# A change to a kernel

A Trainium2 kernel in raw Bass. Each change is traced through the code before it is run; then its result is given, and at the end why.

## The inputs

The reference program's inputs, by name, type and shape:

~~~text
L0_attn_x: float32 [8, 256, 256]
L0_attn_Wq: float32 [256, 2048]
L0_attn_Wk: float32 [256, 512]
L0_attn_Wv: float32 [256, 512]
L0_attn_Wo: float32 [2048, 256]
L0_attn_gq: float32 [128]
L0_attn_gk: float32 [128]
L0_ffn_gate_w: float32 [8, 256]
L0_ffn_w1: float32 [8, 176, 256]
L0_ffn_w2: float32 [8, 256, 176]
L0_ffn_w3: float32 [8, 176, 256]
L0_ffn_sw1: float32 [176, 256]
L0_ffn_sw2: float32 [256, 176]
L0_ffn_sw3: float32 [176, 256]
L0_ffn_expert_bias: float32 [8]
L0_c: float32 [8, 256]
L0_wmod: float32 [256, 1536]
L1_attn_w_q: float32 [128, 256]
L1_attn_w_k: float32 [128, 256]
L1_attn_w_v: float32 [128, 256]
L1_attn_w_o: float32 [256, 128]
L1_attn_gate: float32 [1]
L1_attn_M: float32 [128, 128]
L1_attn_z: float32 [128]
L1_ffn_norm_w: float32 [256]
L1_ffn_gate_w: float32 [16, 256]
L1_ffn_gate_b: float32 [16]
L1_ffn_w1: float32 [16, 512, 256]
L1_ffn_b1: float32 [16, 512]
L1_ffn_w2: float32 [16, 256, 256]
L1_ffn_b2: float32 [16, 256]
L1_c: float32 [8, 256]
L1_wmod: float32 [256, 1536]
~~~

## The kernel

This version passes the check below. Parts that the changes do not touch are left out, as marked.

~~~python
import numpy as np
import concourse.bass as bass
from concourse import mybir
from contextlib import ExitStack
ALU = mybir.AluOpType
ACT = mybir.ActivationFunctionType
AXX = mybir.AxisListType.X
F32 = mybir.dt.float32
BF16 = mybir.dt.bfloat16
U32 = mybir.dt.uint32
I32 = mybir.dt.int32
NB, NT, NU = 8, 16, 128
# ... lines 13 to 18 left out
SIGNAL = {
    stage: name
    for name, stages in {
        "kv_on_pe": "k_mm v_mm k_t", "kv_on_dve": "k_var k_n k_out", "kv_on_act": "k_sq v_out",
        "rsqrt_on_pool": "ln_rs k_rs q_rs f_rs", "norm_on_dve": "ln_var ln_x",
# ... lines 24 to 27 left out
        "gain_on_pool": "f_gain f_x",
        "set_on_act": "silu_t gate_t", "set_on_dve": "b1_one gate zrow ones_v", "set_on_pool": "zeros zrow_0",
        "count_on_pe": "n_mm n_pre n_sel", "count_on_dve": "n_blk n_tab n_bi",
        "block_on_pe": "x_t h_mm y_mm", "block_on_act": "w_in x_out e_tanh", "block_on_dve": "e_a e_b e_g e_act y_out",
        "b2_on_pe": "g_t g_mm", "b2_on_dve": "g_add",
        "lin_on_pe": "qk_mm vv_mm ls_mm num o1_t wo1", "lin_on_dve": "el_min el_out ls_mask den o1", "lin_on_act": "el_exp vv_out o1_out",
        "res_on_dve": "res",
    }.items()
    for stage in stages.split()
}
ENGINE = {
# ... lines 39 to 45 stand in the diff
               "s_act .72 s_x .88 d_act .7 k_var .18 k_n .7 k_out .75 q_out .7 q_var .9 s_max .84 s_rec .18 res 1.7 el_min .7 el_out .7 ls_mask .56 den .65 o1 .7",
        "POOL": "y_add 1.6 tok .3 zeros .3 w0_in 1.6 zrow_0 .5 ln_rs .75 k_rs 1.05 q_rs 1.05 f_rs .75 q_sq 1.08 f_mul 1.3 f_add 1.3 f_gain 1.1 f_x 1.15 f_send 1.2",
        "SP": "clear 2.0 w12 1.0 xb 1.2 w2x 1.2 store .1 bc .1 mod_store .1 acc_zero 2.8 zrow_store 2.0",
    }.items()
    for stage, weight in zip(stages.split()[::2], stages.split()[1::2])
}
HOP, LANDING = 0.2, {"bc": 5.0, "mod_store": 4.0, "clear": 14.0, "w12": 11.0, "xb": 3.2, "w2x": 3.5, "y_add": 4.0, "f_send": 3.0, "store": 4.0}
LANDED = {"x0": 4.5, "cT": 4.0, "wmA": 6.0, "wk": 10.0, "wv": 11.5, "wq": 17.0, "wo": 24.0, "x": 30.0, "wmB": 45.0, "wm1": 50.0, "sw": 55.0, "small1": 55.0, "tables": 20.0, "w0": 60.0}
class Once:
    def __init__(self, eng):
        self.eng, self.passed = eng, {}
    def wait_ge(self, sem, value):
        if self.passed.get(sem.name, 0) < value:
            self.passed[sem.name] = value
            self.eng.wait_ge(sem, value)
class Chain:
    def __init__(self, sem):
        self.sem, self.n = sem, 0
    def up(self):
        self.n += 1
        return 1
class Plan:
# ... lines 68 to 72 left out
    def add(self, stage, *key, slot=0, by=1, bank=None, first=False, last=False):
        k = (stage, *key)
        sem = SIGNAL.get(stage, stage), slot
# ... lines 76 to 81 left out
        if last:
# ... lines 83 to 93 left out
        bank = ask.get("bank")
# ... lines 95 to 108 left out
    def run(self, until=None):
        while self.chains and (until is None or until not in self.end):
# ... lines 111 to 122 left out
            self.add(stage, *key, slot=ask.get("slot", 0), by=ask.get("by", 1), bank=bank, first=ask.get("first", False), last=ask.get("last", False))
            self.clock[self.engine(ask)] = t + weight
            end = self.end[(stage, *key)] = t + weight + LANDING.get(stage, 0)
            if bank is not None:
# ... lines 127 to 130 left out
                if ask.get("last"):
# ... lines 132 to 140 left out
def do(stage, *key, **how):
    return {"do": (stage, *key), **how}
def lay_out():
# ... lines 144 to 148 left out
    def to_h(l, b, *after):
        yield from norm(2 * l, b, *after)
        yield do("ln_x", 2 * l, b, after=[("h_t", l, b - 1)] * (b > 0) + [("res", 1, b - 1)] * (l == 1 and b > 0))
        bk = yield do("h_t", l, b, first=True, after=([("modc_out", 0)] + [("q_mm", 8 * b - 9)] * (b >= 2) if l == 0 else [("modc_out", 1)] + [("vv_mm", b - 1)] * (b > 0)))
        yield do("h_mod", l, b, bank=bk, last=True)
    def keys(b, t):
# ... lines 155 to 158 left out
        yield do("k_n", b, t, bank=bk, last=True, after=[("k_t", b - 1, t)] * (b > 0))
        bk = yield do("k_t", b, t, first=True, after=[("scores", 16 * (b - 1) - 1)] * (b >= 2))
        yield do("k_out", b, t, bank=bk, last=True)
    def values(b, t):
        bk = yield do("v_mm", b, t, first=True, after=[("h_mod", 0, b), ("in", "wv")] + [("pv", 16 * (b - 1) - 1)] * (b >= 2))
        yield do("v_out", b, t, bank=bk, last=True)
# ... lines 165 to 170 left out
    def start():
# ... lines 172 to 174 left out
        yield do("modc_out", 0, bank=bk, last=True)
# ... lines 176 to 182 left out
    def fill():
        yield do("zeros")
        yield do("w0_in", by=0, after=[("in", "wo")])
# ... lines 186 to 196 left out
    def mod_rows(l):
        for n in (1, 2):
            bk = yield do("mod_mm", l, n, first=True, after=[("silu", l), ("in", "wm1" if l else "wmB")])
            yield do("mod_out", l, n, bank=bk, last=True, after=[("mod_store", 0)] * l)
# ... lines 201 to 204 left out
        if l == 1:
            bk = yield do("modc_mm", 1, first=True)
            yield do("modc_out", 1, bank=bk, last=True)
            for b in range(2):
                yield do("bc", 1, b, slot=4 + b, by=16, aside=True)
            p.chain(LATE, no_rows())
        else:
            for b in range(3):
                yield do("bc", 0, b, slot=b, by=16, aside=True)
            yield from mod_rows(1)
    def queries():
        for n in range(NU // 2):
            b = n // 8
            bk = yield do("q_mm", n, first=True, leave=0, after=[("h_mod", 0, b), ("in", "wq")] + [("scores", 2 * n - 3)] * (n >= 2))
            yield do("q_out", n, bank=bk, last=True, after=[("q_sq", n - 1), ("q_t", n - 1)] * (n > 0))
            yield do("q_sq", n, aside=True, after=[("q_var", n - 1)] * (n > 0))
# ... lines 221 to 234 stand in the diff
        yield do("p_tout", u, bank=3 + u % 2, after=[("pv", u - 2)] * (u >= 2))
        yield do("pv", u, bank=3 + u % 2, after=[("v_out", b, 0), ("v_out", b, 1)])
        yield do("o_out", u, bank=3 + u % 2, last=True, after=[("wo", u - 2)] * (u >= 2))
        yield do("wo", u, bank=5, first=(h == 0), after=[("in", "wo")] + [("wo", u - 1)] * (u > 0))
        if h == 0 and b + 1 < NB:
            p.chain(KV, att_kv(b + 1))
        if h == 15:
            yield do("res", 0, b, bank=5, last=True, after=[("bc", 0, b)])
            p.chain(EARLY, ffn0(b))
    def ffn0(b):
        prev = b > 0
# ... lines 246 to 251 left out
        yield do("f_hb", 0, b, bank=bk, last=True, aside=True)
# ... lines 253 to 262 left out
    def shared(b, i):
# ... lines 264 to 266 left out
        yield do("s_act", b, i, bank=bk, last=True)
        bk = yield do("s_t", b, i, first=True)
        yield do("s_at", b, i, bank=bk, last=True)
        bk = yield do("d_y", b, i, first=True, after=[("d_at", b, i, 0), ("d_at", b, i, 1)])
        yield do("s_x", b, i, bank=bk, last=True)
# ... lines 272 to 275 left out
    def dense(b, i, r):
        before = [("d_act", b, 0, 6 + r)] if i else [("d_act", b - 1, 1, 6 + r)] * (b > 0)
        for e in range(r, 8, 2):
# ... lines 279 to 281 left out
            yield do("d_act", b, i, e, bank=bk, last=True)
    def turned(b, i, h):
        was = [("d_y", b, 0)] if i else [("d_y", b - 1, 1)] * (b > 0)
        bk = yield do("d_t", b, i, h, first=True, after=[("d_act", b, i, e) for e in INSIDE[h]] + was)
        yield do("d_at", b, i, h, bank=bk, last=True)
    def lin_attn(b):
        yield from to_h(1, b, ("s_x", b, 0), *[("res", 1, b - 1)] * (b > 0))
        f0 = yield do("qk_mm", b, first=True, aside=True)
        f1 = yield do("vv_mm", b, first=True)
        yield do("el_min", b, bank=f0, after=[("qk_mm", b)])
        yield do("el_exp", b, aside=True)
        yield do("vv_out", b, bank=f1, last=True, after=[("vv_mm", b)])
        yield do("el_out", b, bank=f0, last=True, after=[("el_exp", b)])
        f0 = yield do("ls_mm", b, first=True)
        yield do("ls_mask", b, bank=f0, last=True)
        f = []
        for t in range(2):
            f.append((yield do("num", b, t, first=True, aside=(t == 0))))
        for t in range(2):
            yield do("den", b, t, bank=f[t], after=[("num", b, t)])
        for t in range(2):
            yield do("o1", b, t, bank=f[t], last=True)
        f0 = yield do("o1_t", b, first=True)
        yield do("o1_out", b, bank=f0, last=True)
        f0 = yield do("wo1", b, first=True, after=[("bc", 1, b)])
        yield do("res", 1, b, bank=f0, last=True)
        p.chain(LATE, ffn1(b))
    def ffn1(b):
# ... lines 310 to 320 left out
        yield do("f_ht", 1, b, bank=bk, last=True)
        bk = yield do("f_gate", 1, b, first=True)
        yield do("f_top", 1, b, bank=bk, last=True)
# ... lines 324 to 332 left out
        yield do("f_pos", 1, b, bank=bk, last=True, after=[("f_rank", 1, b)])
# ... lines 334 to 336 left out
    def offsets(b):
        bk = yield do("g_t", b, first=True)
        yield do("g_out", b, bank=bk, last=True, after=[("g_mm", b - 1)] * (b > 0))
        bk = yield do("g_mm", b, first=True)
        yield do("g_add", b, bank=bk, last=True)
# ... lines 342 to 346 left out
    def spread(part):
# ... lines 348 to 352 left out
        yield do("n_bi", part, bank=bk, last=True)
    def last_weights():
        yield do("w12", 0, by=48, aside=True, after=[("pv", NU - 17), ("k_mm", NB - 1, 1), ("v_mm", NB - 1, 0), ("v_mm", NB - 1, 1)])
        yield do("w12", 1, by=32, aside=True, after=[("q_mm", NU // 2 - 1)])
        yield do("w12", 2, by=64, aside=True, after=[("wo", NU - 1)])
    def block(n):
        after = [("n_bi", 0), ("store", PART - 1), ("f_send", 1, PART - 1, 1, 3)] + [("y_out", n - RINGS[0]), ("tok", n - RINGS[0])] * (n >= RINGS[0])
# ... lines 360 to 364 left out
        yield do("x_out", n, bank=1, last=True, late=0, after=[("h_mm", n - 2)] * (n >= 2))
# ... lines 366 to 372 left out
        yield do("y_out", n, bank=4 + n % 2, last=True, after=[("y_add", n - 3)] * (n >= 3))
# ... lines 374 to 376 left out
    def clamp(n):
        yield do("e_b", n, bank=2 + n % 2, last=True, after=[("e_a", n)] + [("y_mm", n - 3)] * (n >= 3))
# ... lines 379 to 381 left out
    def weights_out():
        for n in range(FIRST):
            yield do("w2x", n, slot=n % 4, by=16, aside=True, after=[("n_bi", 0), ("wo", NU - 1)] + [("y_mm", n - 4)] * (n >= 4))
# ... lines 385 to 401 left out
    for n in range(lo - 1, hi + 3):
        if n + 1 < hi:
# ... lines 404 to 406 left out
            p.add("x_out", n + 1, bank=bk, last=True)
        if lo <= n < hi:
# ... lines 409 to 412 left out
            p.add("e_b", n, bank=bk, last=True)
        if lo <= n - 3 < hi:
            p.add("y_out", n - 3, bank=5 + n % 3, last=True)
# ... lines 416 to 429 left out
def build(nc, I, out):
    with ExitStack() as ctx:
        def sb(name, shape, dt=F32):
            return ctx.enter_context(nc.sbuf_tensor(name, shape, dt))
        plan = lay_out()
        sems = {k: ctx.enter_context(nc.semaphore(f"{k[0]}_{k[1]}")) for k in plan.count}
        LOADS = ("x0", "x1", "x2", "x3", "x4", "cT", "wmA", "wmB", "wm1", "ident", "wk", "wv", "wq", "wo", "gqk", "tables", "cb16", "sw", "small1", "bias", "w0")
        L = {k: ctx.enter_context(nc.semaphore(f"in_{k}")) for k in LOADS}
# ... lines 438 to 440 left out
        def done(stage, *key):
            slot, n = plan.value[(stage, *key)]
            return sems[slot], n
        def mine(stage, *key):
            return sems[plan.value[(stage, *key)][0]]
        bank = [ctx.enter_context(nc.psum_tensor(f"bank{i}", [128, 512], F32)) for i in range(8)]
# ... lines 447 to 450 left out
        RB = sb("RB", [128, 12608])
        X = sb("X", [128, NT, 256])
        BC = sb("BC", [128, 6, 1024])
        SC = sb("SC", [128, 10392])
        RC = RB[:, 5504:12608]
# ... lines 456 to 460 left out
        wo1 = RC[:, 6848:7104]
# ... lines 462 to 476 left out
        P = RB[:, 0:1536].rearrange("p (r n) -> p r n", r=4)
# ... lines 478 to 500 left out
        sact = sc(F0 + 1536, 704).rearrange("p (r n) -> p r n", r=2)
        actT = SC[0:88, F0 + 2240:F0 + 2752].rearrange("p (r c n) -> p r c n", r=2, c=2)
        hhB = sc(F0 + 2752, 256).bitcast(BF16).rearrange("p (t c n) -> p t c n", t=2, c=2)
        dt = sc(F0 + 3008, 352).rearrange("p (r n) -> p r n", r=2)
        dact = sc(F0 + 3360, 704).bitcast(BF16)
        dactT = sc(F0 + 4064, 704).bitcast(BF16).rearrange("p (c n) -> p c n", c=11)
        nw_ = free[:, 0:400], sc(F1, 400)
        h1, s1T, xnL = pair(sc(LA, 512)), pair(sc(LA + 1024, 512)), pair(sc(LA + 2178, 512))
        e1 = sc(LA + 512, 512)
        V1, A1 = pair(sc(LA + 1536, 258)), sc(LA + 1794, 384)
        o1b, O1T = pair(e1[:, 0:256]), e1[:, 256:512]
# ... lines 512 to 519 stand in the diff
        iotaE = sb("iotaE", [128, 16])
        baseE = sb("baseE", [128, 16])
        ecol = sb("ecol", [16, 4])
        iotaB = sb("iotaB", [16, 80])
        tokid = sb("tokid", [128, 17], U32)
        rowB = sb("rowB", [1, 80])
        gqk = sb("gqk", [128, 3])
        modT = sb("modT", [128, 2, 4, 8])
        ebias = sb("ebias", [128, 8])
        gw1 = sb("gw1", [128, 2, 16])
        gb1 = sb("gb1", [128, 16])
# ... lines 531 to 550 left out
        qs = sb("qs", [128, 2, 8])
        sm = sb("sm", [128, 4, 8])
# ... lines 553 to 569 left out
        def row(l, b, a):
            return BC[:, (b % 3, 4 + b % 2)[l], a:a + 256].unsqueeze(1).broadcast_to([128, 2, 256])
# ... lines 572 to 602 left out
        def _(sp):
# ... lines 604 to 610 left out
            sp.dma_start(Wo, I["L0_attn_Wo"].rearrange("(h p) n -> p h n", p=128)).then_inc(L["wo"], 16)
# ... lines 612 to 618 left out
            sp.dma_start(wo1, I["wo1"]).then_inc(L["small1"], 16)
# ... lines 620 to 622 left out
            sp.dma_start(gb1[:, :], I["L1_ffn_gate_b"].rearrange("(a n) -> a n", a=1).broadcast_to([128, 16])).then_inc(L["small1"], 16)
            sp.dma_start(nw[:, :], I["nw"]).then_inc(L["small1"], 16)
            sp.dma_start(b1[:, :, :].rearrange("p j e -> p (j e)"), I["b1"]).then_inc(L["bias"], 16)
            sp.dma_start(b2[:, :], I["L1_ffn_b2"]).then_inc(L["bias"], 16)
            sp.dma_start(Mz[:, 0:128], I["L1_attn_M"]).then_inc(L["small1"], 16)
            sp.dma_start(Mz[:, 128:129], I["L1_attn_z"].rearrange("(p a) -> p a", a=1)).then_inc(L["small1"], 16)
            sp.dma_start(gat[:, 0:1], I["L1_attn_gate"].rearrange("(a n) -> a n", a=1).broadcast_to([128, 1])).then_inc(L["small1"], 16)
# ... lines 630 to 632 left out
            def bc(l, b):
# ... lines 634 to 645 left out
                sp.dma_start(BC[:, (b % 3, 4 + b % 2)[l], :], modD[l][b:b + 1, 512:1536].broadcast_to([128, 1024])).then_inc(mine("bc", l, b), 16)
            def acc_zero():
                on.wait_ge(*done("zeros"))
                sp.dma_start(accD.rearrange("(a p) n -> p a n", p=128), zz.unsqueeze(1).broadcast_to([128, 16, 256])).then_inc(mine("acc_zero"), 16)
# ... lines 650 to 652 left out
            def clear(j):
                on.wait_ge(*done("zrow"))
                to_rows = xsD[128:128 + 16 * REG, :].rearrange("(e a p) n -> a p e n", e=16, p=128)
                sp.dma_start(to_rows[j], zt.unsqueeze(1).broadcast_to([128, 16, ROW])).then_inc(mine("clear", j), 16)
            def xb(n):
# ... lines 658 to 668 left out
                else:
# ... lines 670 to 674 left out
                    on.wait_ge(*done("wo1", NB - 1))
# ... lines 676 to 680 left out
            def w2x(n):
                on.wait_ge(*done("n_bi", n >= FIRST))
                on.wait_ge(*done("wo", NU - 1))
# ... lines 684 to 687 left out
            def w12(i):
                if i == 0:
                    on.wait_ge(*done("pv", NU - 17))
# ... lines 691 to 694 left out
                elif i == 1:
                    on.wait_ge(*done("q_mm", NU // 2 - 1))
                    parts = ((0, 4), (14, 15))
                else:
                    on.wait_ge(*done("wo", NU - 1))
# ... lines 700 to 713 left out
        def _(pe):
# ... lines 715 to 783 left out
            def f_rank(l, b):
# ... lines 785 to 789 left out
                on.wait_ge(L["cb16"], 32)
                clear("f_rank", l, b)
                for i in range(2):
                    pe.matmul(ps[:, 16 * i:16 * i + 16], ones_b, Macc[:, b, :], start=True, stop=False)
                    if i == 1:
                        pe.matmul(ps[:, 16:32], ones_b, Mj[:, 0, :], start=False, stop=False)
                    m = pe.matmul(ps[:, 16 * i:16 * i + 16], ustrict, Mj[:, i, :], start=False, stop=True)
# ... lines 797 to 819 left out
            def d_t(b, i, h):
# ... lines 821 to 823 left out
                on.wait_ge(L["cb16"], 32)
                clear("d_t", b, i, h)
                for k, c in enumerate(PIECES[h]):
                    m = pe.transpose(ps[:, 128 * k:128 * k + 128], dact[:, 128 * c:128 * c + 128], identb)
# ... lines 828 to 834 left out
                for c in range(2):
                    pe.matmul(ps[:, 0:256], actT[:, i, c, :], sw2[:, c, :], start=(c == 0), stop=False)
                for c in range(11):
                    m = pe.matmul(ps[:, 0:256], dactT[:, c, :], w2[:, c, :], start=False, stop=(c == 10))
                m.then_inc(mine("d_y", b, i), 1)
            def p_t(u):
                on.wait_ge(*done("p_norm", u))
                clear("p_t", u)
                for n in range(3):
                    m = pe.transpose(psum("p_t", u)[:, n * 128:n * 128 + 128], P[:, u % 4, n * 128:n * 128 + 128], ident[:, :])
                m.then_inc(mine("p_t", u), 1)
# ... lines 846 to 860 stand in the diff
                on.wait_ge(L["wq"], 16)
                clear("q_mm", p)
                for t in range(2):
                    for c in range(2):
                        m = pe.matmul(psum("q_mm", p)[:, t * 256:t * 256 + 256], hT[:, b % 2, c, t * 128:t * 128 + 128], Wq[:, c, h * 128:h * 128 + 256], start=(c == 0), stop=(c == 1))
                m.then_inc(mine("q_mm", p), 1)
            def q_t(p):
                on.wait_ge(*done("q_out", p))
                on.wait_ge(L["ident"], 16)
                clear("q_t", p)
                for i in range(2):
                    for t in range(2):
                        m = pe.transpose(psum("q_t", p)[:, i * 256 + t * 128:i * 256 + t * 128 + 128], qrow[:, t * 256 + i * 128:t * 256 + i * 128 + 128], ident[:, :])
                m.then_inc(mine("q_t", p), 1)
            def pv(u):
# ... lines 876 to 880 left out
                pe.matmul(psum("pv", u)[:, 0:256], v[:, 0, :], PT[:, u % 2, 0:256], start=True, stop=False, skip_group_check=True)
                pe.matmul(psum("pv", u)[:, 128:256], v[:, 1, :], PT[:, u % 2, 256:384], start=False, stop=True, skip_group_check=True).then_inc(mine("pv", u), 1)
            def wo(u):
                h = u % 16
                on.wait_ge(*done("o_out", u))
                on.wait_ge(L["wo"], 16)
                if h == 0:
                    clear("wo", u)
                for t in range(2):
                    m = pe.matmul(bank[5][:, t * 256:t * 256 + 256], OT[:, u % 2, t * 128:t * 128 + 128], Wo[:, h, :], start=(h == 0 and t == 0), stop=(h == 15), skip_group_check=True)
                m.then_inc(mine("wo", u), 1)
            def n_mm(part):
# ... lines 893 to 895 left out
                pe.matmul(ps[0:16, 0:1], Mt, ones_b[:, 0:1], start=True, stop=True)
                pe.matmul(ps[0:1, 16:32], ones_b[:, 0:1], Mt, start=True, stop=True).then_inc(mine("n_mm", part), 1)
            def n_pre(part):
                on.wait_ge(*done("n_blk", part))
                pe.matmul(psum("n_pre", part)[0:16, 40:41], ustrict[0:16, 0:16], spb[0:16, 0:1], start=True, stop=True).then_inc(mine("n_pre", part), 1)
# ... lines 901 to 936 left out
            def g_mm(b):
                on.wait_ge(*done("g_out", b))
                on.wait_ge(L["bias"], 32)
# ... lines 940 to 943 left out
            def qk_mm(b):
                ps = psum("qk_mm", b)
                on.wait_ge(*done("h_mod", 1, b))
                on.wait_ge(L["small1"], 128)
                clear("qk_mm", b)
# ... lines 949 to 951 left out
                m.then_inc(mine("qk_mm", b), 1)
            def vv_mm(b):
                ps = psum("vv_mm", b)
                clear("vv_mm", b)
# ... lines 956 to 958 left out
                m.then_inc(mine("vv_mm", b), 1)
            def ls_mm(b):
                ps = psum("ls_mm", b)
                on.wait_ge(*done("el_out", b))
                clear("ls_mm", b)
                pe.matmul(ps[:, 0:256], s1T[:, 1, 0:128], s1T[:, 0, 0:256], start=True, stop=True)
                pe.matmul(ps[:, 256:384], s1T[:, 1, 128:256], s1T[:, 0, 128:256], start=True, stop=True).then_inc(mine("ls_mm", b), 1)
            def num(b, t):
                ps = psum("num", b, t)
                on.wait_ge(*done("ls_mask", b))
                on.wait_ge(*done("vv_out", b))
                clear("num", b, t)
# ... lines 971 to 976 left out
                m.then_inc(mine("num", b, t), 1)
            def o1_t(b):
                on.wait_ge(*done("o1", b, 1))
                clear("o1_t", b)
                for t in range(2):
                    m = pe.transpose(psum("o1_t", b)[:, t * 128:t * 128 + 128], o1b[:, t, :], ident[:, :])
                m.then_inc(mine("o1_t", b), 1)
            def wo1_mm(b):
                on.wait_ge(*done("o1_out", b))
                clear("wo1", b)
                for t in range(2):
                    m = pe.matmul(psum("wo1", b)[:, t * 256:t * 256 + 256], O1T[:, t * 128:t * 128 + 128], wo1[:, :], start=True, stop=True)
                m.then_inc(mine("wo1", b), 1)
            run = {"h_t": h_t, "k_mm": k_mm, "v_mm": v_mm, "k_t": k_t, "mod_mm": mod_mm, "modc_mm": modc_mm, "f_t": f_t, "f_gate": f_gate, "f_rank": f_rank,
                   "s_mm": s_mm, "s_t": s_t, "d_mm": d_mm, "d_t": d_t, "d_y": d_y, "p_t": p_t, "scores": scores, "q_mm": q_mm, "q_t": q_t, "pv": pv, "wo": wo, "n_mm": n_mm,
                   "n_pre": n_pre, "n_sel": n_sel, "x_t": x_t, "h_mm": h_mm, "y_mm": y_mm, "g_t": g_t, "g_mm": g_mm, "qk_mm": qk_mm, "vv_mm": vv_mm, "ls_mm": ls_mm,
                   "num": num, "o1_t": o1_t, "wo1": wo1_mm}
# ... lines 994 to 997 left out
        def _(act):
# ... lines 999 to 1001 left out
            def silu_t(l):
                on.wait_ge(L["cT"], 16)
                act.activation(th[:, l, :, :], cT[:, l, :, :], ACT.Tanh, scale=0.5).then_inc(mine("silu_t", l), 1)
                if l == 0:
                    tables()
            def tables():
                for k, n in enumerate(("L0_attn_gq", "L0_attn_gk")):
                    act.dma_start(gqk[:, k:k + 1], I[n].rearrange("(p a) -> p a", a=1)).then_inc(L["gqk"], 16)
# ... lines 1010 to 1012 left out
                act.dma_start(ebias[:, :], I["L0_ffn_expert_bias"].rearrange("(a n) -> a n", a=1).broadcast_to([128, 8])).then_inc(L["tables"], 16)
            def h_mod(l, b):
# ... lines 1015 to 1017 left out
                if l == 0 and b >= 2:
                    on.wait_ge(*done("q_mm", 8 * b - 9))
                if l == 1 and b:
                    on.wait_ge(*done("vv_mm", b - 1))
                for c in range(2):
                    m = act.activation(dst[:, c, :], ps[:, c * 256:c * 256 + 256], ACT.Identity, bias=modT[:, l, c, b:b + 1], scale=modT[:, l, 2 + c, b:b + 1])
                m.then_inc(mine("h_mod", l, b), 1)
            def k_sq(b, t):
                ps = psum("k_sq", b, t)
                on.wait_ge(*done("k_mm", b, t))
                if (b, t) != (0, 0):
                    on.wait_ge(*done("k_sq", b - 1 + t, 1 - t))
                for g in range(4):
                    on.wait_ge(junk_own.sem, junk_own.n)
                    m = act.activation(junk[:, 0:128], ps[:, g * 128:g * 128 + 128], ACT.Square, accum_out=ss[:, t, g:g + 1])
                    if g < 3:
                        m.then_inc(junk_own.sem, junk_own.up())
                m.then_inc(mine("k_sq", b, t), 1)
            def v_out(b, t):
                on.wait_ge(*done("v_mm", b, t))
                if b >= 2:
# ... lines 1039 to 1052 stand in the diff
                    on.wait_ge(*done("pv", u - 2))
                act.activation(PT[:, u % 2, :], psum("p_tout", u)[:, 0:384], ACT.Copy).then_inc(mine("p_tout", u), 1)
            def q_tout(p):
                on.wait_ge(*done("q_t", p))
                if p >= 2:
                    on.wait_ge(*done("scores", 2 * p - 3))
                act.activation(qT[:, p % 2, :, :].rearrange("p h n -> p (h n)"), psum("q_tout", p)[:, :], ACT.Copy).then_inc(mine("q_tout", p), 1)
            def p_norm(u):
                s = sm[:, u % 4, :]
                on.wait_ge(*done("s_exp", u))
                on.wait_ge(*done("s_rec", u))
                act.activation(P[:, u % 4, 0:128], P[:, u % 4, 0:128], ACT.Copy, scale=s[:, 6:7])
                act.activation(P[:, u % 4, 128:384], P[:, u % 4, 128:384], ACT.Copy, scale=s[:, 7:8]).then_inc(mine("p_norm", u), 1)
            def o_out(u):
                on.wait_ge(*done("pv", u))
                if u >= 2:
                    on.wait_ge(*done("wo", u - 2))
                act.activation(OT[:, u % 2, :], psum("o_out", u)[:, 0:256], ACT.Copy).then_inc(mine("o_out", u), 1)
            def gate_t():
                on.wait_ge(L["small1"], 128)
                act.activation(gat[:, 1:2], gat[:, 0:1], ACT.Tanh, scale=0.5).then_inc(mine("gate_t"), 1)
            def f_sq(b):
                v = route(1)
                on.wait_ge(*done("f_add", 1, b))
                for i in range(2):
                    m = act.activation(v["xn"][:, i, :], v["hh"][:, i, :], ACT.Square, accum_out=v["w"][:, i:i + 1])
                m.then_inc(mine("f_sq", b), 1)
            def f_src(b):
# ... lines 1081 to 1086 left out
                for i in range(2):
                    m = act.activation(v["src"][:, i, 0:256], v["hh"][:, i, :], ACT.Copy, scale=v["w"][:, 4 + i:5 + i])
                m.then_inc(mine("f_src", b), 1)
            def f_gb(b):
# ... lines 1091 to 1093 left out
                act.activation(route(1)["src"][:, :, 273:529], row(1, b, 768), ACT.Copy, scale=0.5).then_inc(mine("f_gb", b), 1)
            def f_ht(l, b):
# ... lines 1096 to 1102 left out
                else:
                    on.wait_ge(L["small1"], 128)
                    for c in range(2):
                        m = act.activation(v["hhT"][:, :, c, :], ps[:, :].rearrange("p (t c n) -> p t c n", t=2, c=2)[:, :, c, :], ACT.Copy, scale=nw[:, c:c + 1])
# ... lines 1107 to 1112 left out
            def d_tanh(b, i, e):
# ... lines 1114 to 1120 left out
                act.activation(dt[:, r, :], psum("d_tanh", b, i, e)[:, 0:176], ACT.Tanh, scale=gh[:, i, 0, e:e + 1]).then_inc(mine("d_tanh", b, i, e), 1)
# ... lines 1122 to 1126 left out
            def f_sig(b, i):
# ... lines 1128 to 1130 left out
                act.activation(route(0)["sc"][:, i, :], psum("f_sig", b, i)[:, 352:360], ACT.Tanh, scale=0.5).then_inc(mine("f_sig", b, i), 1)
            def f_exp(b):
                v = route(1)
                on.wait_ge(*done("f_top", 1, b))
                for i in range(2):
                    m = act.activation(v["gk"][:, i, :], v["v8"][:, i, 0:4], ACT.Exp, bias=v["w"][:, 88 + i:89 + i], accum_out=v["w"][:, 90 + i:91 + i])
                m.then_inc(mine("f_exp", b), 1)
            def s_tanh(b, i):
# ... lines 1139 to 1141 left out
                act.activation(sact[:, i, 0:176], psum("s_tanh", b, i)[:, 0:176], ACT.Tanh, scale=0.5).then_inc(mine("s_tanh", b, i), 1)
            def s_at(b, i):
                on.wait_ge(*done("s_t", b, i))
                act.activation(actT[:, i, :, :], psum("s_at", b, i)[0:88, 0:256].rearrange("p (c n) -> p c n", c=2), ACT.Copy, scale=0.5).then_inc(mine("s_at", b, i), 1)
            def w_in(n):
# ... lines 1147 to 1152 left out
                for c in range(2):
                    m = act.activation(WS[:, n % 2, c, :], W1[:, bass.ds(r, 1), c, :].rearrange("p a n -> p (a n)"), ACT.Copy, scale=nw[:, c:c + 1])
# ... lines 1155 to 1160 left out
            def e_tanh(n):
# ... lines 1162 to 1164 left out
                act.activation(AC[:, n % 2, :], AA[:, n % 2, :], ACT.Tanh, scale=0.851).then_inc(mine("e_tanh", n), 1)
# ... lines 1166 to 1170 left out
            def el_exp(b):
                on.wait_ge(*done("el_min", b))
                act.activation(e1, e1, ACT.Exp).then_inc(mine("el_exp", b), 1)
            def vv_out(b):
                on.wait_ge(*done("vv_mm", b))
                on.wait_ge(*done("ones_v"))
                if b:
                    on.wait_ge(*done("num", b - 1, 1))
                act.activation(V1[:, :, 0:128], pair(psum("vv_out", b)[:, 0:256]), ACT.Copy).then_inc(mine("vv_out", b), 1)
            def o1_out(b):
                on.wait_ge(*done("o1_t", b))
                if b:
                    on.wait_ge(*done("wo1", b - 1))
                act.activation(O1T, psum("o1_out", b)[:, 0:256], ACT.Copy).then_inc(mine("o1_out", b), 1)
            junk_own = Chain(own["act"])
            run = {"silu_t": silu_t, "h_mod": h_mod, "k_sq": k_sq, "v_out": v_out, "s_exp": s_exp, "p_tout": p_tout, "p_norm": p_norm, "q_tout": q_tout, "o_out": o_out, "gate_t": gate_t, "f_sq": f_sq,
# ... lines 1187 to 1192 left out
        def _(dve):
# ... lines 1194 to 1274 left out
            def f_top(l, b):
                v, E = route(l), EXPERTS[l]
                if l == 0:
# ... lines 1278 to 1282 left out
                    dve.tensor_tensor(v["lg"], v["sc"], ebias[:, :].unsqueeze(1).broadcast_to([128, 2, E]), ALU.add).then_inc(ch.sem, ch.up())
                else:
                    on.wait_ge(*done("f_gate", l, b))
                    dve.tensor_tensor(v["lg"], pair(psum("f_top", l, b)[:, 0:2 * E]), gb1[:, :].unsqueeze(1).broadcast_to([128, 2, E]), ALU.add).then_inc(ch.sem, ch.up())
# ... lines 1287 to 1297 left out
            def f_hot(l, b):
# ... lines 1299 to 1303 left out
                dve.tensor_tensor(v["oh"], iotaE[:, 0:E].unsqueeze(1).unsqueeze(1).broadcast_to([128, 2, K, E]),
                                  v["ixf"][:, :, 0:K].unsqueeze(3).broadcast_to([128, 2, K, E]), ALU.is_equal).then_inc(ch.sem, ch.up())
                on.wait_ge(ch.sem, ch.n)
                m = dve.tensor_reduce(v["pr"], v["oh"].rearrange("p t k e -> p t e k"), AXX, ALU.add)
# ... lines 1308 to 1347 left out
            def f_w(l, b):
                v = route(l)
                on.wait_ge(*done("f_sum", l, b))
                dve.tensor_tensor(v["gk"], v["gk"], v["w"][:, 92:94].unsqueeze(2).broadcast_to([128, 2, 4]), ALU.mult).then_inc(ch.sem, ch.up())
# ... lines 1352 to 1355 left out
                dve.tensor_tensor(v["tmp"], v["oh"], v["gk"].unsqueeze(3).broadcast_to([128, 2, 4, 16]), ALU.mult).then_inc(ch.sem, ch.up())
                on.wait_ge(ch.sem, ch.n)
                dve.tensor_reduce(v["src"][:, :, 257:273], v["tmp"].rearrange("p t k e -> p t e k"), AXX, ALU.add).then_inc(mine("f_w", l, b), 1)
            def f_pos(l, b):
# ... lines 1360 to 1362 left out
                dve.tensor_tensor(v["pr"], pair(psum("f_pos", l, b)[:, 0:2 * E]), baseE[:, 0:E].unsqueeze(1).broadcast_to([128, 2, E]), ALU.add).then_inc(ch.sem, ch.up())
                on.wait_ge(ch.sem, ch.n)
                dve.tensor_tensor(v["tmp"], v["oh"], v["pr"].unsqueeze(2).broadcast_to([128, 2, K, E]), ALU.mult).then_inc(ch.sem, ch.up())
                on.wait_ge(ch.sem, ch.n)
                dve.tensor_reduce(v["dst"], v["tmp"], AXX, ALU.add).then_inc(ch.sem, ch.up())
# ... lines 1368 to 1379 left out
                on.wait_ge(*done("d_y", b, i))
                dve.tensor_tensor(a, psum("s_x", b, i)[:, 0:256], BC[:, b % 3, 768:1024], ALU.mult).then_inc(ch.sem, ch.up())
                on.wait_ge(ch.sem, ch.n)
                dve.tensor_tensor(X[:, j, :], X[:, j, :], a, ALU.add).then_inc(mine("s_x", b, i), 1)
            def k_var(b, t):
                on.wait_ge(*done("k_sq", b, t))
                dve.tensor_scalar(ss[:, t, 4:8], ss[:, t, 0:4], 1.0 / 128, 1e-6, ALU.mult, ALU.add).then_inc(mine("k_var", b, t), 1)
            def k_n(b, t):
                ps = psum("k_n", b, t)
                on.wait_ge(*done("k_rs", b, t))
                if b:
# ... lines 1391 to 1397 stand in the diff
                ps = psum("k_out", b, t)
                on.wait_ge(*done("k_t", b, t))
                on.wait_ge(*done("k_n", 0, 0))
                if b >= 2:
                    on.wait_ge(*done("scores", 16 * (b - 1) - 1))
                dve.tensor_scalar(kT[:, b % 2, :, t * 128:t * 128 + 128], ps[:, :].rearrange("p (g n) -> p g n", g=4), gqk[:, 2:3], None, ALU.mult).then_inc(mine("k_out", b, t), 1)
            def b1_one():
                on.wait_ge(L["bias"], 32)
                dve.tensor_scalar(b1[:, 2:4, :], b1[:, 2:4, :], 1.0, None, ALU.add).then_inc(mine("b1_one"), 1)
            def g_add(b):
                hh = route(1)["hh"]
# ... lines 1409 to 1419 left out
            def q_out(p):
                on.wait_ge(*done("q_mm", p))
                if p:
                    on.wait_ge(*done("q_sq", p - 1))
                    on.wait_ge(*done("q_t", p - 1))
                dve.tensor_copy(qrow, psum("q_out", p)[:, :]).then_inc(mine("q_out", p), 1)
            def q_var(p):
                on.wait_ge(*done("q_sq", p))
                if p >= 2:
                    on.wait_ge(*done("q_rs", p - 2))
                dve.tensor_reduce(qs[:, p % 2, 0:4].rearrange("p (h t) -> p h t", h=2), sq.rearrange("p (t h n) -> p h t n", t=2, h=2), AXX, ALU.add).then_inc(ch.sem, ch.up())
                on.wait_ge(ch.sem, ch.n)
                dve.tensor_scalar(qs[:, p % 2, 0:4], qs[:, p % 2, 0:4], 128e-6, None, ALU.add).then_inc(mine("q_var", p), 1)
            def s_max(u):
# ... lines 1434 to 1444 stand in the diff
                dve.reciprocal(s[:, 6:8], s[:, 4:6]).then_inc(mine("s_rec", u), 1)
            def res(l, b):
                ps, tmp, g = psum("res", l, b), (resA, xnL)[l], BC[:, (b % 3, 4 + b % 2)[l], 0:256]
                on.wait_ge(*(done("wo", 16 * b + 15) if l == 0 else done("wo1", b)))
                on.wait_ge(*done("bc", l, b))
                if l == 1:
                    on.wait_ge(*done("h_t", 1, b))
                for t in range(2):
                    j = 2 * b + t
                    dve.tensor_tensor(tmp[:, t, :], ps[:, t * 256:t * 256 + 256], g, ALU.mult).then_inc(ch.sem, ch.up())
                    on.wait_ge(ch.sem, ch.n)
# ... lines 1456 to 1541 left out
            def el_min(b):
                on.wait_ge(*done("qk_mm", b))
                if b:
                    on.wait_ge(*done("wo1", b - 1))
                dve.tensor_scalar(e1, psum("el_min", b)[:, :], 0.0, None, ALU.min).then_inc(mine("el_min", b), 1)
            def el_out(b):
                on.wait_ge(*done("el_exp", b))
                if b:
                    on.wait_ge(*done("num", b - 1, 1))
                dve.scalar_tensor_tensor(s1T.rearrange("p a n -> p (a n)"), psum("el_out", b)[:, :], 0.0, e1, ALU.max, ALU.add).then_inc(mine("el_out", b), 1)
            def ls_mask(b):
                on.wait_ge(*done("ls_mm", b))
                on.wait_ge(L["cb16"], 32)
                dve.tensor_tensor(A1, psum("ls_mask", b)[:, 0:384], mask1[:, :], ALU.mult).then_inc(mine("ls_mask", b), 1)
            def den(b, t):
                ps = psum("den", b, t)
                on.wait_ge(*done("num", b, t))
                dve.tensor_scalar(dn[:, t, 0:1], ps[:, 384:385], 1e-6, None, ALU.add).then_inc(ch.sem, ch.up())
                m = dve.tensor_scalar(dn[:, t, 1:2], ps[:, 128:129], 1e-6, None, ALU.add)
                if t == 1:
# ... lines 1562 to 1567 left out
                    m = dve.tensor_tensor(dn[:, :, 4:6], dn[:, :, 2:4], gat[:, 2:4].unsqueeze(1).broadcast_to([128, 2, 2]), ALU.mult)
# ... lines 1569 to 1575 left out
            run = {"silu": silu, "modc_out": modc_out, "mod_out": mod_out, "mod_clamp": mod_clamp, "mod_one": mod_one, "ln_var": ln_var, "ln_x": ln_x,
                   "f_mul": f_mul, "f_add": f_add, "f_var": f_var, "f_top": f_top, "f_hot": f_hot, "f_gw": f_gw, "d_act": d_act, "f_sum": f_sum, "f_macc": f_macc, "f_w": f_w,
                   "f_pos": f_pos, "s_act": s_act, "s_x": s_x, "k_var": k_var, "k_n": k_n, "k_out": k_out, "b1_one": b1_one, "g_add": g_add,
                   "gate": gate, "zrow": zrow, "q_out": q_out, "q_var": q_var, "s_max": s_max, "s_rec": s_rec, "res": res,
# ... lines 1580 to 1585 left out
        def _(pool):
            on = Once(pool)
            pool.dma_start(cb16[:, :], I["cb16"]).then_inc(L["cb16"], 16)
            pool.dma_start(mask1[:, :], I["mask1"]).then_inc(L["cb16"], 16)
            def pow_half(dst, src, n, sem):
                on.wait_ge(consts_set, 2)
                pool.tensor_tensor(dst, src, half[:, 0:n], ALU.pow).then_inc(sem, 1)
            def ln_rs(k, b):
                on.wait_ge(*done("ln_var", k, b))
                pow_half(rs[:, 2 * b:2 * b + 2, 1], rs[:, 2 * b:2 * b + 2, 0], 2, mine("ln_rs", k, b))
            def k_rs(b, t):
                on.wait_ge(*done("k_var", b, t))
                pow_half(kr[:, t, 0:4], ss[:, t, 4:8], 4, mine("k_rs", b, t))
# ... lines 1599 to 1605 stand in the diff
                pow_half(rt[:, 1, 4:6], rt[:, 1, 2:4], 2, mine("f_rs", b))
            def q_sq(p):
                on.wait_ge(*done("q_out", p))
                if p:
                    on.wait_ge(*done("q_var", p - 1))
                pool.tensor_tensor(sq, qrow, qrow, ALU.mult).then_inc(mine("q_sq", p), 1)
            def f_mul(l, b):
                if l == 0 and b < NB - 1:
                    modulate(pool, on, l, b)
            def f_add(l, b):
                if l == 0 and b < NB - 1:
# ... lines 1617 to 1634 left out
            def w0_in():
                on.wait_ge(L["wo"], 16)
# ... lines 1637 to 1655 left out
            def merge():
                on.wait_ge(*done("y_add", NBLK - 2))
                on.wait_ge(*done("y_add", NBLK - 1))
                for i in range(4):
                    pool.dma_start(out_r[512 * i:512 * i + 512, :].rearrange("(a c) n -> a (c n)", c=8), accD[512 * i:512 * i + 512, :].rearrange("(a c) n -> a (c n)", c=8),
                                   accum_op=ALU.add, max_dma_last_dim=8192).then_inc(mine("merge"), 16)
            run = {"ln_rs": ln_rs, "k_rs": k_rs, "q_rs": q_rs, "f_rs": f_rs, "q_sq": q_sq, "f_mul": f_mul, "f_add": f_add, "f_gain": f_gain, "f_x": f_x,
                   "f_send": f_send, "zeros": zeros, "w0_in": w0_in, "zrow_0": zrow_0, "tok": tok, "y_add": y_add, "merge": merge}
            for stage, *key in plan.order:
                if stage in run:
                    run[stage](*key)
# ... lines 1667 to 1674 stand in the diff
    c["iotaE"] = np.tile(e, (128, 1))
    c["base"] = np.tile(128 + REG * e, (128, 1)).astype(np.float32)
    c["ecol"] = np.stack([e, 128 + REG * e, e, e], 1).astype(np.float32)
    c["iotaB"] = np.tile(np.arange(80, dtype=np.float32), (16, 1))
    c["tokid"] = (128 * np.arange(17)[None, :] + k[:, None]).astype(np.uint32)
    c["rowB"] = (128 * np.arange(80, dtype=np.float32))[None, :]
    return c
def kernel(**inputs):
    import concourse.bacc as _bacc
    from concourse.bass_utils import run_bass_kernel_spmd as _run
    a = {k: np.asarray(v) for k, v in inputs.items()}
# ... lines 1686 to 1688 left out
    f["cT"] = np.stack([a["L0_c"], a["L1_c"]]).reshape(2, 8, 2, 128).transpose(3, 0, 2, 1).reshape(128, 32)
    f["gw1"] = a["L1_ffn_gate_w"].reshape(-1, 2, 128).transpose(2, 1, 0).reshape(128, -1)
    f["sw13"] = np.concatenate([a["L0_ffn_sw1"], a["L0_ffn_sw3"], a["L0_ffn_gate_w"]], 0).T
    f["sw2"] = a["L0_ffn_sw2"].T
    f["w13"] = np.concatenate([a["L0_ffn_w1"], a["L0_ffn_w3"]], 1).transpose(2, 0, 1).reshape(256, 8 * 352)
    f["w2"] = a["L0_ffn_w2"].transpose(0, 2, 1).reshape(8 * 176, 256)
    f["wqkv"] = np.concatenate([a["L1_attn_w_q"], a["L1_attn_w_k"], a["L1_attn_w_v"]], 0).T
    f["nw"] = a["L1_ffn_norm_w"].reshape(2, 128).T
    f["wo1"] = a["L1_attn_w_o"].T
# ... lines 1698 to 1704 left out
    for name, v in f.items():
        v = np.ascontiguousarray(v)
# ... lines 1707 to 1712 left out
~~~

## The check

Each version is built for the chip and then run in the instruction-level simulator with its race detector on. The run must end, and the outputs must be finite and agree with the reference within bounds. A version can fail by a data race, a semaphore race, a deadlock, NaN or inf, wrong values, a read of memory that it has not written, or a refusal by the build. The simulator fills memory that was never written with NaN and refuses most reads of bytes that still belong to an earlier tile. The race detector takes semaphore waits and drains, with what follows from them, as order. Queue order serves between TensorE's matmuls and transposes, except in the row-tile case below; on another engine it does not order a compute instruction's write after an earlier compute instruction's read, whatever the distance. It also counts as data races, when nothing orders them, two engines on one PSUM bank and 32-partition quadrant, reads included; two matmuls from different row tiles of one tiling mode into one bank and quadrant; and two Pool instructions in which different Q7 cores both read or both write the same 16 partitions, the cores being counted from each operand's start partition. A wait on an engine's compute instruction covers its earlier compute instructions. Most reads of SBUF or PSUM bytes last written under another tensor's name are refused, padding included.

## Change 1, to the kernel above

~~~diff
--- before.py
+++ after.py
@@ -39,7 +39,7 @@
     stage: (engine, float(weight))
     for engine, stages in {
         "PE": "n_mm .25 n_pre .2 n_sel .95 x_t .25 h_mm 1.8 y_mm .95 g_t .25 g_mm .95 h_t .45 k_mm 1.72 v_mm 1.72 k_t .45 mod_mm 1.72 modc_mm 3.6 f_t .45 f_gate .9 f_rank .4 s_mm 1.2 s_t .22 d_mm .3 d_t .42 d_y 2.15 "
-              "p_t .33 scores .78 q_mm 1.73 q_t .45 pv .65 wo .87 qk_mm 1.73 vv_mm .87 ls_mm .65 num .56 o1_t .22 wo1 .87",
+              "p_t .33 scores .67 q_mm 1.73 q_t .45 pv .65 wo .87 qk_mm 1.73 vv_mm .87 ls_mm .65 num .56 o1_t .22 wo1 .87",
         "ACT": "w_in 1.65 x_out .38 e_tanh .43 g_out .4 h_mod 1.05 k_sq 1.6 v_out .6 f_ht .62 f_hb .62 f_sig .2 f_sq .9 f_src .9 f_gb .6 f_exp .7 s_tanh .3 s_at .38 d_tanh .32 d_at .7 "
                "silu_t .3 gate_t .2 s_exp 1.15 p_tout .5 q_tout .62 p_norm .82 o_out .4 el_exp .64 vv_out .4 o1_out .4",
         "DVE": "n_blk .9 n_tab 1.0 n_bi .5 e_a .65 e_b .95 e_g .43 e_act .43 y_out .5 g_add .75 silu .4 b1_one .1 gate .2 zrow .13 ones_v .06 mod_out .7 mod_clamp 1.5 mod_one .3 modc_out .3 ln_var 1.25 ln_x .76 f_var .2 f_top 1.05 f_hot .75 f_gw .5 f_sum .3 f_macc .2 f_w .9 f_pos .95 "
@@ -221,14 +221,14 @@
             bk = yield do("q_t", n, first=True, leave=0)
             yield do("q_tout", n, bank=bk, last=True, after=[("scores", 2 * n - 3)] * (n >= 2))
             yield do("q_var", n, after=[("q_sq", n)])
-            yield do("q_rs", n, after=[("s_exp", 2 * n - 3)] * (n >= 2))
+            yield do("q_rs", n, after=[("s_max", 2 * n - 3)] * (n >= 2))
     def unit(u):
         b, h = u // 16, u % 16
         yield do("scores", u, bank=1 + u % 2, first=True, after=[("q_tout", u // 2), ("k_out", b, 0), ("k_out", b, 1)] + [("scores", u - 1)] * (u > 0))
         if u + 1 < NU:
             p.chain(UNIT, unit(u + 1))
-        yield do("s_max", u, bank=1 + u % 2, after=[("q_rs", u // 2)])
-        yield do("s_exp", u, bank=1 + u % 2, last=True, after=[("p_t", u - 4)] * (u >= 4))
+        yield do("s_max", u, bank=1 + u % 2, last=True, after=[("q_rs", u // 2)] + [("p_t", u - 4)] * (u >= 4))
+        yield do("s_exp", u)
         yield do("s_rec", u)
         yield do("p_norm", u)
         yield do("p_t", u, bank=3 + u % 2, first=True, after=[("p_t", u - 1)] * (u > 0))
@@ -512,8 +512,9 @@
         mrow, mtmp = SC[0:8, LA:LA + 1536], SC[0:8, F1 + 1024:F1 + 1536]
         zz = sc(F1, 256)
         ident = sb("ident", [128, 128])
-        cb16 = sb("cb16", [128, 128 * 4], BF16)
-        identb, triadd, ustrict, ones_b = (cb16[:, 128 * i:128 * i + 128] for i in range(4))
+        cb16 = sb("cb16", [128, 128 * 6], BF16)
+        identb, ustrict, ones_b = (cb16[:, 128 * i:128 * i + 128] for i in range(3))
+        causal = cb16[:, 384:768]
         mask1 = sb("mask1", [128, 384], BF16)
         onesf = sb("onesf", [128, 1])
         half = sb("half", [128, 16])
@@ -846,15 +847,12 @@
             def scores(u):
                 b, h = u // 16, u % 16
                 ps, q, k = bank[1 + u % 2], qT[:, (u // 2) % 2, u % 2, :], kT[:, b % 2, h // 4, :]
-                on.wait_ge(L["cb16"], 32)
                 on.wait_ge(*done("q_tout", u // 2))
                 on.wait_ge(*done("k_out", b, 0))
                 on.wait_ge(*done("k_out", b, 1))
                 clear("scores", u)
-                pe.matmul(ps[:, 0:128], q[:, 0:128], k[:, 0:128], start=True, stop=False, skip_group_check=True)
-                pe.matmul(ps[:, 128:384], q[:, 128:256], k[:, 0:256], start=False, stop=False, skip_group_check=True)
-                diagonal = ps[:, :].rearrange("p (t n) -> p t n", t=2)[:, :, 0:128]
-                pe.matmul(diagonal, identb, triadd.unsqueeze(1).broadcast_to([128, 2, 128]), start=False, stop=True, skip_group_check=True).then_inc(mine("scores", u), 1)
+                pe.matmul(ps[:, 0:128], q[:, 0:128], k[:, 0:128], start=True, stop=True)
+                pe.matmul(ps[:, 128:384], q[:, 128:256], k[:, 0:256], start=True, stop=True).then_inc(mine("scores", u), 1)
             def q_mm(p):
                 b, h = p // 8, 2 * (p % 8)
                 on.wait_ge(*done("h_mod", 0, b))
@@ -1039,14 +1037,10 @@
                     on.wait_ge(*done("pv", 16 * (b - 1) - 1))
                 act.activation(Vt[:, b % 2, t, :], psum("v_out", b, t)[:, :], ACT.Copy).then_inc(mine("v_out", b, t), 1)
             def s_exp(u):
-                ps, s = bank[1 + u % 2], sm[:, u % 4, :]
-                rq = qs[:, (u // 2) % 2, 4 + 2 * (u % 2):6 + 2 * (u % 2)]
+                s = sm[:, u % 4, :]
                 on.wait_ge(*done("s_max", u))
-                on.wait_ge(*done("q_rs", u // 2))
-                if u >= 4:
-                    on.wait_ge(*done("p_t", u - 4))
-                act.activation(P[:, u % 4, 0:128], ps[:, 0:128], ACT.Exp, bias=s[:, 2:3], scale=rq[:, 0:1], accum_out=s[:, 4:5])
-                act.activation(P[:, u % 4, 128:384], ps[:, 128:384], ACT.Exp, bias=s[:, 3:4], scale=rq[:, 1:2], accum_out=s[:, 5:6]).then_inc(mine("s_exp", u), 1)
+                act.activation(P[:, u % 4, 0:128], P[:, u % 4, 0:128], ACT.Exp, bias=s[:, 2:3], scale=-1.0, accum_out=s[:, 4:5])
+                act.activation(P[:, u % 4, 128:384], P[:, u % 4, 128:384], ACT.Exp, bias=s[:, 3:4], scale=-1.0, accum_out=s[:, 5:6]).then_inc(mine("s_exp", u), 1)
             def p_tout(u):
                 on.wait_ge(*done("p_t", u))
                 if u >= 2:
@@ -1391,7 +1385,7 @@
                     on.wait_ge(*done("k_t", b - 1, t))
                 if b == 0 and t == 0:
                     on.wait_ge(L["gqk"], 32)
-                    dve.tensor_tensor(gqk[:, 2:3], gqk[:, 0:1], gqk[:, 1:2], ALU.mult).then_inc(ch.sem, ch.up())
+                    dve.scalar_tensor_tensor(gqk[:, 2:3], gqk[:, 0:1], -1.0, gqk[:, 1:2], ALU.mult, ALU.mult).then_inc(ch.sem, ch.up())
                 dve.tensor_tensor(kn[:, t, :].rearrange("p (g n) -> p g n", g=4), ps[:, :].rearrange("p (g n) -> p g n", g=4),
                                   kr[:, t, 0:4].unsqueeze(2).broadcast_to([128, 4, 128]), ALU.mult).then_inc(mine("k_n", b, t), 1)
             def k_out(b, t):
@@ -1434,11 +1428,12 @@
                 ps, s = bank[1 + u % 2], sm[:, u % 4, :]
                 rq = qs[:, (u // 2) % 2, 4 + 2 * (u % 2):6 + 2 * (u % 2)]
                 on.wait_ge(*done("scores", u))
-                dve.tensor_reduce(s[:, 0:1], ps[:, 0:128], AXX, ALU.max).then_inc(ch.sem, ch.up())
-                dve.tensor_reduce(s[:, 1:2], ps[:, 128:384], AXX, ALU.max).then_inc(ch.sem, ch.up())
-                on.wait_ge(ch.sem, ch.n)
                 on.wait_ge(*done("q_rs", u // 2))
-                dve.scalar_tensor_tensor(s[:, 2:4], s[:, 0:2], -1.0, rq, ALU.mult, ALU.mult).then_inc(mine("s_max", u), 1)
+                on.wait_ge(L["cb16"], 32)
+                if u >= 4:
+                    on.wait_ge(*done("p_t", u - 4))
+                dve.tensor_tensor_reduce(P[:, u % 4, 0:128], ps[:, 0:128], causal[:, 0:128], rq[:, 0:1], 1e38, ALU.add, ALU.min, s[:, 2:3]).then_inc(ch.sem, ch.up())
+                dve.tensor_tensor_reduce(P[:, u % 4, 128:384], ps[:, 128:384], causal[:, 128:384], rq[:, 1:2], 1e38, ALU.add, ALU.min, s[:, 3:4]).then_inc(mine("s_max", u), 1)
             def s_rec(u):
                 s = sm[:, u % 4, :]
                 on.wait_ge(*done("s_exp", u))
@@ -1599,7 +1594,7 @@
             def q_rs(p):
                 on.wait_ge(*done("q_var", p))
                 if p >= 2:
-                    on.wait_ge(*done("s_exp", 2 * p - 3))
+                    on.wait_ge(*done("s_max", 2 * p - 3))
                 pow_half(qs[:, p % 2, 4:8], qs[:, p % 2, 0:4], 4, mine("q_rs", p))
             def f_rs(b):
                 on.wait_ge(*done("f_var", b))
@@ -1667,8 +1662,8 @@
 def consts():
     k = np.arange(128)
     c = {"ident": np.eye(128, dtype=np.float32)}
-    tri = (k[None, :] > k[:, None]) * np.float32(-1e30)
-    c["cb16"] = np.concatenate([np.eye(128), tri, k[None, :] > k[:, None], np.ones((128, 128))], 1).astype(np.float32)
+    tri = (k[None, :] > k[:, None]) * np.float32(1e30)
+    c["cb16"] = np.concatenate([np.eye(128), k[None, :] > k[:, None], np.ones((128, 128)), tri, 0 * tri, tri], 1).astype(np.float32)
     keep = (k[None, :] >= k[:, None]).astype(np.float32)
     c["mask1"] = np.concatenate([keep, np.ones((128, 128), np.float32), keep], 1).astype(np.float32)
     e = np.arange(16, dtype=np.float32)
~~~

### Trace

1. Hunks in order:
   - The PE weight of `scores` drops from .78 to .67, a planning number.
   - Plan: `q_rs` n follows `s_max` 2n-3 in place of `s_exp` 2n-3. `s_max` becomes the last user of bank 1+u%2 and gains `p_t` u-4. `s_exp` has no bank.
   - `cb16` goes from 4 to 6 blocks of 128. `triadd` goes, `ustrict` and `ones_b` shift, and `causal` is columns 384:768.
   - `scores`: no `cb16` wait, no mask matmul, two closed groups.
   - `s_exp`: reads P in place with scale -1.0. Its waits on `q_rs` and `p_t` go.
   - `k_n`: `gqk[:, 2:3]` is negated.
   - `s_max`: two `tensor_tensor_reduce` calls write P slot u%4 and `s[:, 2:4]`.
   - Pool `q_rs` waits on `s_max`.
   - `consts`: tri is positive, and the blocks are reordered and extended.

2. Weight. It can reorder the emission. Stages are emitted in plan order, and each printed wait names a stage that is either in its `after` list, or earlier in its chain. A different interleaving keeps those edges. The scheduler's body is left out.

3. `q_rs` reuse of `qs[:, p%2, 4:8]`. Take p=2: the slot was last used by p=0, whose units are 0 and 1, and 2p-3 = 1. For p=63 the slot belongs to p=61, units 122 and 123, and 2p-3 = 123. Do other readers of `rq` remain? `s_exp` no longer names `rq`; only `s_max` reads it. A wait on `s_max` 2p-3 covers the earlier DVE instructions, `s_max` 2p-4 among them. The earlier Pool write q_rs(p-2) was waited on by those same `s_max` stages. Closed by `on.wait_ge(*done("s_max", 2 * p - 3))`.

4. Banks 1 and 2. scores(0) fills bank 1, scores(1) bank 2, scores(2) bank 1 again. `clear("scores", 2)` must now follow s_max(0). Its body is left out, but the plan marks `s_max` `last=True`, as it marked `s_exp` before. Does ACT still read the bank? The new `s_exp` reads only P. The increment is on the second DVE instruction, so the first read is covered too. At u=127 bank 2 is freed by s_max(127), and the later `x_t` and `h_mm` users take their clears from the same record.

5. Mask layout. After the constants change the blocks are eye, k>row, ones, tri, 0, tri, which makes 6·128 = 768 columns. `identb` is 0:128, `ustrict` 128:256, `ones_b` 256:384, `causal` 384:768. The score columns are 0:128 for query tile 0 and 128:384 for query tile 1 against keys 0..255. The old mask hit 0:128 and 256:384. The new one gives tri, zeros, tri on 0:128, 128:256, 256:384. The positions match. Whether a left-out line still names `triadd` is not visible. The SBUF growth is 512 bytes per partition; the total cannot be formed.

6. PE accumulation. The first matmul starts and stops on columns 0:128. The second, with `start=True`, clears bits over the whole bank, yet nothing later adds to 0:128, and the Trainium skill's PSUM page says only bits are cleared, not data. Both outputs survive. Columns 384:512 are not read by `s_max`.

7. Removed `cb16` wait on PE. Who else reads `identb`, `ustrict` or `ones_b`? `f_rank` and `d_t` both print `on.wait_ge(L["cb16"], 32)`. `n_mm` and `n_pre` use them after routing, whose `f_rank` stages have already waited. The `scores` matmuls no longer read `cb16`. The new DVE reader has its own wait for 32, both Pool loads complete. Some PE stages are left out and cannot be judged.

8. Values. kT carries the negated gain: `scalar_tensor_tensor` computes (gq·-1)·gk. So ps = -S. Adding `causal` gives -S, or about 1e30 where masked. Multiplying by rq > 0 gives P = -S·rq. The min over the row is -max(S·rq), placed in `s[:, 2]`. ACTIVATE computes exp(-1·P + s2) = exp(S·rq - max). The sign is right, and the masked entries are exp(about -1e29), which is 0. If the scale were applied before the addition, the masked entries would be 1e30 and the result the same. The seed 1e38 lies above every row's minimum, since each row has its diagonal key. In bf16 1e30 stays finite, and its product with rq near 0.09 is finite.
   Does anything else use `gqk[:, 2:3]`? The only printed reader is `k_out`, and it waits `k_n` 0,0, whose increment follows the negation on DVE.

9. Legality of the new DVE instruction. in0 is PSUM fp32, in1 is SBUF bf16: one PSUM tensor input, as the vector rules ask. `rq[:, 0:1]` is a [128, 1] pointer scalar. The outputs are fp32 in SBUF. All operands start at partition 0, and the two tensor inputs are not both in SBUF, so the quadrant hang does not arise. Whether the builder takes an AP as scale in this call is not stated by the Trainium skill; the argument positions (scale, seed, two ops, accumulator) fit the use.

10. P slot reuse, now written by DVE. At u=4 slot 0 was read by p_t(0) and rewritten by p_norm(0) and s_exp(0). s_max(4) waits `p_t` 0; p_t(0) waited `p_norm` 0, which waited `s_exp` 0 and `s_rec` 0. At u=127 the wait is for 123. For u<4 there is no earlier unit. P is a view of `RB`, so the tensor's name stays the same, and the two writes cover columns 0:384. Could an earlier occupant of RB be live at u=0? s_max(0) is behind `scores` 0 and `q_rs` 0, and the old `s_exp` added only ACT's own order; loads into RB are in part left out.

11. `sm` columns. s2:4 of unit u-4 were read by s_exp(u-4), covered by the `p_t` chain. s4:6 are written by s_exp(u) behind `s_max` u, which follows s_rec(u-4) through p_norm(u-4). s6:8 are read by p_norm(u-4), which is also covered. Columns 0:2 are unused now.

12. ACT in place. s_exp reads and writes P[0:128] in one instruction at equal addresses. The second takes 128:384 with other bias and accumulator columns. The DVE writes are ordered by `on.wait_ge(*done("s_max", u))`, which covers both reduces. `p_norm` waits `s_exp` before rewriting. The lost `q_rs` and `p_t` waits are implied through `s_max`.

13. Deadlock. s_max(u) needs p_t(u-4), which needs p_norm(u-4), s_exp(u-4), s_rec(u-4). Could s_rec(u-4) sit behind s_max(u) on DVE? The plan lists `("p_t", u - 4)` for `s_max`, so s_rec(u-4) is emitted earlier. q_rs(p) needs s_max(2p-3), which needs q_rs(p-2): no cycle.

14. Weighing. No printed line yields a fault. The riskiest new access is the DVE write into P slot u%4, closed by `on.wait_ge(*done("p_t", u - 4))`. The remaining doubt is the builder's acceptance of a pointer scale and the SBUF total. The forecast is a pass.

Verdict before the run: it passes the check (chance of passing: 79 in 100).

### Result

The version passed the check. It also gave the right result on a Trainium2 chip.

## Why change 1 passed

A near version produced NaN or inf:

~~~text
NonfiniteError: sm has 127 nonfinite elements, 99.21875%
~~~

From that version to this one (the hunks that bear on the fault; 4 others are left out):

~~~diff
--- before.py
+++ after.py
@@ -1038,12 +1038,8 @@
                 act.activation(Vt[:, b % 2, t, :], psum("v_out", b, t)[:, :], ACT.Copy).then_inc(mine("v_out", b, t), 1)
             def s_exp(u):
-                ps, s = bank[1 + u % 2], sm[:, u % 4, :]
-                rq = qs[:, (u // 2) % 2, 4 + 2 * (u % 2):6 + 2 * (u % 2)]
+                s = sm[:, u % 4, :]
                 on.wait_ge(*done("s_max", u))
-                on.wait_ge(*done("q_rs", u // 2))
-                if u >= 4:
-                    on.wait_ge(*done("p_t", u - 4))
-                act.activation(P[:, u % 4, 0:128], ps[:, 0:128], ACT.Exp, bias=s[:, 2:3], scale=-1.0, accum_out=s[:, 4:5])
-                act.activation(P[:, u % 4, 128:384], ps[:, 128:384], ACT.Exp, bias=s[:, 3:4], scale=-1.0, accum_out=s[:, 5:6]).then_inc(mine("s_exp", u), 1)
+                act.activation(P[:, u % 4, 0:128], P[:, u % 4, 0:128], ACT.Exp, bias=s[:, 2:3], scale=-1.0, accum_out=s[:, 4:5])
+                act.activation(P[:, u % 4, 128:384], P[:, u % 4, 128:384], ACT.Exp, bias=s[:, 3:4], scale=-1.0, accum_out=s[:, 5:6]).then_inc(mine("s_exp", u), 1)
             def p_tout(u):
                 on.wait_ge(*done("p_t", u))
@@ -1390,5 +1386,5 @@
                 if b == 0 and t == 0:
                     on.wait_ge(L["gqk"], 32)
-                    dve.tensor_tensor(gqk[:, 2:3], gqk[:, 0:1], gqk[:, 1:2], ALU.mult).then_inc(ch.sem, ch.up())
+                    dve.scalar_tensor_tensor(gqk[:, 2:3], gqk[:, 0:1], -1.0, gqk[:, 1:2], ALU.mult, ALU.mult).then_inc(ch.sem, ch.up())
                 dve.tensor_tensor(kn[:, t, :].rearrange("p (g n) -> p g n", g=4), ps[:, :].rearrange("p (g n) -> p g n", g=4),
                                   kr[:, t, 0:4].unsqueeze(2).broadcast_to([128, 4, 128]), ALU.mult).then_inc(mine("k_n", b, t), 1)
@@ -1667,5 +1663,5 @@
     k = np.arange(128)
     c = {"ident": np.eye(128, dtype=np.float32)}
-    tri = (k[None, :] > k[:, None]) * np.float32(-1e30)
+    tri = (k[None, :] > k[:, None]) * np.float32(1e30)
     c["cb16"] = np.concatenate([np.eye(128), k[None, :] > k[:, None], np.ones((128, 128)), tri, 0 * tri, tri], 1).astype(np.float32)
     keep = (k[None, :] >= k[:, None]).astype(np.float32)
~~~

The riskiest point is the sign. `s_max` now takes a minimum, so masked scores must be very large and real scores negated. Three places agree. `k_n` multiplies the gain by -1.0, so the bank holds -S. `tri` is +1e30, so a masked key never wins the `ALU.min`. `s_exp` reads the masked, scaled P with `scale=-1.0`. The bias is then minus the row maximum, the row's largest term is exp(0) = 1, and the sum cannot be zero.

The near version kept the positive gain and a `tri` of -1e30. Every row with a masked key in its diagonal block got a minimum near -1e30·rq. Its `s_exp` added that bias to the raw bank, so every exponential became 0, the sum 0, and `dve.reciprocal(s[:, 6:8], s[:, 4:6])` infinite.

The count fits: `k[None, :] > k[:, None]` masks something in rows 0 to 126 and nothing in row 127, and 127 of 128 is 99.21875%. The message names only `sm`. A 128-element operand suggests a [128, 1] column such as `s[:, 6:7]` read by `p_norm`, likely. The rule is arithmetic from the code; the nonfinite refusal is the message's.

P slot reuse is held by `on.wait_ge(*done("p_t", u - 4))`.

The trace in hindsight. The forecast was right. Step 8 decided it: negated gain, positive mask, minimum and scale -1.0 traced together; step 10 closed the slot reuse. Step 2 is false where it says "each printed wait names a stage that is either in its `after` list, or earlier in its chain": `vv_out` waits on `ones_v`, which is in neither as printed. The changed waits do not depend on that. Step 7 rested on a guess for `n_mm` and `n_pre`, and steps 2, 4 and 10 on left-out lines of the scheduler, `clear` and the loads into `RB`. The result settles the open doubts of steps 9 and 14: the build accepts `rq[:, 0:1]` as the scale, and the larger `cb16` fits.

To carry over. When a softmax maximum is folded into a minimum over negated scores, check the sign of the gain, the mask, the reduction and the exponential's scale together, and check that the exponential reads the same scaled values that gave the bias, for a row with masked keys.
